# A change to a kernel

A Trainium2 kernel in raw Bass. Each change is traced through the code before it is run; then its result is given, and at the end why.

## The inputs

From the reference program:

~~~python
kernel_name = 'mk_vit_tower_d1_tok_img1024_r4_64fd41'
~~~

The reference program's inputs, by name, type and shape:

~~~text
x: float32 [4, 5, 128, 128]
L0_tok_W: float32 [320, 256]
L0_tok_gamma: float32 [256]
L0_attn_ln_w: float32 [256]
L0_attn_ln_b: float32 [256]
L0_attn_W_qkv: float32 [256, 768]
L0_attn_b_qkv: float32 [768]
L0_attn_W_proj: float32 [256, 256]
L0_attn_b_proj: float32 [256]
L0_ffn_router_w: float32 [256, 8]
L0_ffn_w_in: float32 [8, 256, 256]
L0_ffn_b_in: float32 [8, 256]
L0_ffn_w_out: float32 [8, 256, 256]
L0_ffn_b_out: float32 [8, 256]
~~~

## The kernel

This version passes the check below. Parts that the changes do not touch are left out, as marked.

~~~python
from contextlib import ExitStack
import concourse.bass as bass
from concourse import mybir
F32 = mybir.dt.float32
F32R = mybir.dt.float32r
BF16 = mybir.dt.bfloat16
U32 = mybir.dt.uint32
ALU = mybir.AluOpType
ACT = mybir.ActivationFunctionType
AX = mybir.AxisListType.X
P = 128
B, N, D, H, DH, E = 4, 256, 256, 16, 16, 8
NT = N // P
NC = D // P
KF = 107
NF = 3
EPS = 1e-5
SCALE = DH ** -0.5
Q_PIECE = [0, 0, 1, 1, 0, 2]
K_PIECE = [0, 1, 0, 1, 2, 0]
SLOTS = len(Q_PIECE)
MROW = SLOTS * DH
KSC = MROW + 3
BY_SWDGE = ((1, 0), (1, 2), (1, 5))
G = 4
def build(nc, xT, w_tok, w_attn, w_in, w_out, columns, row_params, b_out, out):
    with ExitStack() as ctx:
        def sb(name, shape, dt=F32):
            return ctx.enter_context(nc.sbuf_tensor(name, shape, dt))
        def sem(name):
            return ctx.enter_context(nc.semaphore(name))
        bank = [ctx.enter_context(nc.psum_tensor(f"bank{i}", [P, 512], F32)) for i in range(8)]
        ps_s, ps_t, ps_l1 = bank[0:2], bank[2:4], bank[4:6]
        ps_l2, ps_x = bank[6], bank[7]
        cols = sb("cols", [P, P + E + 2 * NC + 4 + E * NC])
        at = [0]
        def columns_of(n):
            at[0] += n
            return cols[:, at[0] - n:at[0]]
        ident, iota, lnw, lnb, bqk = (columns_of(n) for n in (P, E, NC, NC, 4))
        bin_ = columns_of(E * NC).rearrange("p (e c) -> p e c", c=NC)
# ... lines 42 to 54 left out
        OV, OP, OR = 4 * P, 4 * P + D, 4 * P + 2 * D
# ... lines 56 to 66 left out
        def part(a):
            used[0] += a * D
            return stage_o[:, used[0] - a * D:used[0]].rearrange("p (a n) -> p a n", a=a)
        oT, weighted = part(G), part(NT)
        acc, g = [part(NT), part(NT)], [part(NC), part(NC)]
# ... lines 72 to 118 left out
        s_lgmax, s_gate, s_gateT, s_accini, s_acc = sem("s_lgmax"), sem("s_gate"), sem("s_gateT"), sem("s_accini"), sem("s_acc")
# ... lines 120 to 125 left out
        s_wahi, s_wihi, s_wohi = sem("s_wahi"), sem("s_wihi"), sem("s_wohi")
        s_znT, s_p0, s_qkf, s_exp = sem("s_znT"), sem("s_p0"), sem("s_qkf"), sem("s_exp")
        s_oT, s_othi, s_x2hi, s_lgT, s_ex = sem("s_oT"), sem("s_othi"), sem("s_x2hi"), sem("s_lgT"), sem("s_ex")
        s_mrow, s_identb, s_warm = sem("s_mrow"), sem("s_identb"), sem("s_warm")
        s_gelu, s_ghi, s_weighted = sem("s_gelu"), sem("s_ghi"), sem("s_weighted")
        pool_own, s_ones, s_nhalf, s_rstd = sem("pool_own"), sem("s_ones"), sem("s_nhalf"), sem("s_rstd")
        s_wilo, s_wolo, s_glo = sem("s_wilo"), sem("s_wolo"), sem("s_glo")
        s_rem, s_p1, s_p2 = ([sem(f"s_{n}{i}") for i in range(2)] for n in ("rem", "p1_", "p2_"))
        def stacked(images):
            return 16 * (2 * SLOTS * images - len(BY_SWDGE))
        out_v = out.rearrange("b (t p) d -> b p t d", p=P)
        def half(bk, i):
            return bk[:, i * N:(i + 1) * N]
        def both(bk):
            return bk[:, :].rearrange("p (t n) -> p t n", n=N)
        def two(i):
            return slice(2 * i, 2 * i + 2)
        def ps_tok(b):
            return ps_l2 if b == 1 else ps_x
        def ps_qk(b, i):
            return {(0, 1): ps_l1[0], (1, 0): ps_l2}.get((b, i), ps_x)
        def ps_v(b):
            return {0: ps_l1[1], 1: ps_l2}.get(b, ps_x)
        def ps_pv(b, i):
            return (ps_s if b else ps_l1)[i]
        def ps_expert(b, e):
            return ps_x if b == B - 1 and e % 2 else ps_l2
        ps_last = [ps_x, ps_s[0]]
        def slot(st, s):
            return st[s * DH:(s + 1) * DH, :, :].rearrange("d (h m) n -> d h (m n)", m=2)
        block = ctx.enter_context(nc.Block())
        @block.sync
        def _(sp):
            def load_x(b):
                if b >= 1:
                    sp.wait_ge(s_xlo, b)
                sp.dma_start(x_raw[:], xT[:, :, b * N:(b + 1) * N]).then_inc(d_x, 16)
            def stack(b):
                if b >= 1:
                    sp.wait_ge(s_ST, H * b)
                for i, (st, table) in enumerate(((q_st, Q_PIECE), (k_st, K_PIECE))):
                    for pc in range(3):
                        if pc == 0:
                            sp.wait_ge(s_p0, 2 * b + i + 1)
                        else:
                            sp.wait_ge((s_p1, s_p2)[pc - 1][i], b + 1)
                        for s in range(SLOTS):
                            if table[s] == pc and not (b == 0 and (i, s) in BY_SWDGE):
                                sp.dma_start(slot(st, s), piece[pc][:, two(i), :]).then_inc(d_stack, 16)
            def max_rows(b, hh):
                sp.wait_ge(s_mrow, 2 * b + hh + 1)
                sp.dma_start(q_st[MROW:KSC, hh * 8:hh * 8 + 8, :], m_row[:]).then_inc(d_m[hh], 16)
            sp.dma_start(wt_raw, w_tok).then_inc(d_wt, 16)
            load_x(0)
# ... lines 180 to 202 left out
        def _(pool):
            n_own = [0]
            def link(ins):
                n_own[0] += 1
                ins.then_inc(pool_own, 1)
                pool.wait_ge(pool_own, n_own[0])
            def rsqrt(k):
                pool.wait_ge(s_mv, k + 1)
                link(pool.tensor_scalar(var_eps[:], mv[:, :, 1], EPS, None, ALU.add))
                pool.tensor_tensor(rstd[:], var_eps[:], nhalf[:], ALU.pow).then_inc(s_rstd, 1)
            def g_low(b, e):
                k = E * b + e
                pool.wait_ge(s_gelu, k + 1)
                pool.wait_ge(s_ghi, k + 1)
                if k >= 2:
                    pool.wait_ge(s_l2, k - 1)
                pool.tensor_tensor(g_lo[e % 2][:], g[e % 2][:], g_hi[e % 2][:].bitcast(F32), ALU.subtract).then_inc(s_glo, 1)
            def add_weighted(b, e):
                n_weighted[0] += 1
                pool.wait_ge(s_weighted, n_weighted[0])
                if e == 0:
                    pool.wait_ge(s_accini, b + 1)
                else:
                    pool.wait_ge(s_acc, E * b + e)
                pool.tensor_tensor(acc[b % 2][:], weighted[:], acc[b % 2][:], ALU.add).then_inc(s_acc, 1)
            def wi_low(experts, last=False):
                ins = pool.tensor_tensor(wi_lo[:, experts], wi_raw[:, experts], wi_hi[:, experts].bitcast(F32), ALU.subtract)
                if last:
                    ins.then_inc(s_wilo, 1)
            def wo_low():
                pool.tensor_tensor(wo_lo[:], wo_raw, wo_hi[:].bitcast(F32), ALU.subtract).then_inc(s_wolo, 1)
            n_weighted = [0]
            pool.memset(nhalf[:], -0.5).then_inc(s_nhalf, 1)
            pool.wait_ge(s_nhalf, 1)
            pool.memset(v_aug[:, :, :, DH:2 * DH], 1.0).then_inc(s_ones, 1)
            pool.wait_ge(s_ones, 1)
            pool.memset(k_st[MROW:KSC, :, :], 1.0).then_inc(s_ones, 1)
            pool.wait_ge(s_ones, 2)
            for i in range(3):
                rsqrt(ln_index(0, i))
            pool.wait_ge(s_wihi, 1)
            wi_low(slice(0, 4))
            rsqrt(ln_index(1, 0))
            for i, s in BY_SWDGE:
                pc = (Q_PIECE, K_PIECE)[i][s]
                if pc == 0:
                    pool.wait_ge(s_p0, i + 1)
                else:
                    pool.wait_ge((s_p1, s_p2)[pc - 1][i], 1)
                pool.dma_start(slot((q_st, k_st)[i], s), piece[pc][:, two(i), :]).then_inc(d_stack_pool, 16)
            rsqrt(ln_index(1, 1))
            rsqrt(ln_index(1, 2))
            wi_low(slice(4, E), last=True)
            pool.wait_ge(s_wohi, 1)
            wo_low()
            for t in range(B + 1):
                now, front, moe = t < B, 1 <= t < B - 1, t >= 1
                if moe:
                    g_low(t - 1, 0)
                if t >= 2:
                    add_weighted(t - 2, 7)
                if moe:
                    g_low(t - 1, 1)
                    add_weighted(t - 1, 0)
                    g_low(t - 1, 2)
                    add_weighted(t - 1, 1)
                    g_low(t - 1, 3)
                if front:
                    for i in range(3):
                        rsqrt(ln_index(t + 1, i))
                if moe:
                    g_low(t - 1, 4)
                    g_low(t - 1, 5)
                if now:
                    rsqrt(ln_index(t, 3))
                if moe:
                    g_low(t - 1, 6)
                if moe and now:
                    g_low(t - 1, 7)
        @block.scalar
        def _(act):
            act.dma_start(cols[:], columns).then_inc(d_cols, 16)
            act.dma_start(rowp[:], row_params.partition_broadcast(P)).then_inc(d_rowp, 16)
            act.dma_start(bo[:], b_out).then_inc(d_bo, 16)
            def znT_out(b):
                act.wait_ge(s_znTp, b + 1)
                if b == 0:
                    act.wait_ge(d_cols, 16)
                if b >= 1:
                    act.wait_ge(s_znlo, b)
                    act.wait_ge(s_znhi, b)
                act.activation(znT[:, 0, :], half(ps_tok(b), 0), ACT.Identity, bias=lnb[:, 0:1], scale=lnw[:, 0:1])
                act.activation(znT[:, 1, :], half(ps_tok(b), 1), ACT.Identity, bias=lnb[:, 1:2],
                               scale=lnw[:, 1:2]).then_inc(s_znT, 1)
            def qk_out(b, i):
# ... lines 298 to 301 left out
                for m in range(2):
                    last = act.activation(piece[0][:, 2 * i + m, :], half(ps_qk(b, i), m), ACT.Identity,
                                          bias=bqk[:, 2 * i + m:2 * i + m + 1])
                last.then_inc(s_p0, 1)
                for m in range(2):
                    last = act.activation(qk[:, 2 * i + m, :], half(ps_qk(b, i), m), ACT.Identity,
                                          bias=bqk[:, 2 * i + m:2 * i + m + 1])
                last.then_inc(s_qkf, 1)
            n_warm = [0]
            def load_table(func):
                if n_warm[0]:
                    act.wait_ge(s_warm, n_warm[0])
                else:
                    act.wait_ge(s_nhalf, 1)
                n_warm[0] += 1
                act.activation(warm[:], nhalf[:, 0:1], func).then_inc(s_warm, 1)
            def max_rows_out(b, hh):
                k = 2 * b + hh
                act.wait_ge(s_mT, k + 1)
                if k >= 1:
                    act.wait_ge(d_m[(k - 1) % 2], 16 * ((k - 1) // 2 + 1))
                act.activation(m_row[:], ps_x[0:3 * H // 2, 0:N], ACT.Copy).then_inc(s_mrow, 1)
            def exp(b, h):
                act.wait_ge(s_ST, H * b + h + 1)
                if b == 0 and h == 0:
                    act.wait_ge(s_wilo, 1)
                if H * b + h >= 2 * G:
                    act.wait_ge(s_pv, (H * b + h - 2 * G) // G + 1)
                act.activation(probs[:, h % (2 * G), :, :], both(ps_t[h % 2]), ACT.Exp, scale=SCALE).then_inc(s_exp, 1)
            def o_out(b):
                act.wait_ge(s_pv, G * (b + 1))
                if b == 0:
                    act.wait_ge(s_wolo, 1)
                if b >= 1:
                    act.wait_ge(s_onTp, b)
                for i in range(2):
                    last = act.activation(oT[:, 2 * i:2 * i + 2, :], both(ps_pv(b, i)), ACT.Copy)
                last.then_inc(s_oT, 1)
            def oT_high(b):
                act.wait_ge(s_onTp, b + 1)
                if b >= 1:
                    act.wait_ge(s_proj, b)
                act.activation(oT_hi[:], both(ps_s[0]), ACT.Copy).then_inc(s_othi, 1)
            def x2T_high(b):
                act.wait_ge(s_x2Tp, b + 1)
                if b >= 2:
                    act.wait_ge(s_l1, E * (b - 1))
                act.activation(x2T_hi[b % 2][:], both(ps_t[0]), ACT.Copy).then_inc(s_x2hi, 1)
            def logits(b):
                act.wait_ge(s_lgTp, b + 1)
                if b >= 1:
                    act.wait_ge(s_lgp, b)
                act.activation(lgT, ps_t[1][0:E, 0:N], ACT.Copy).then_inc(s_lgT, 1)
            def logits_exp(b):
                act.wait_ge(s_lgmax, b + 1)
                for tt in range(NT):
                    last = act.activation(ex[:, tt, :], ps_t[0][:, tt * E:(tt + 1) * E], ACT.Exp, bias=lg_max[:, tt:tt + 1])
                last.then_inc(s_ex, 1)
            def gelu(b, e):
                k = E * b + e
                act.wait_ge(s_l1, k + 1)
                if k >= 2:
                    act.wait_ge(s_glo, k - 1)
                for hc in range(NC):
                    last = act.activation(g[e % 2][:, hc, :], half(ps_l1[e % 2], hc), ACT.Gelu_apprx_tanh,
                                          bias=bin_[:, e, hc:hc + 1])
                last.then_inc(s_gelu, 1)
                act.wait_ge(s_gelu, k + 1)
                if k >= 2:
                    act.wait_ge(s_l2, k - 1)
                act.activation(g_hi[e % 2][:], g[e % 2][:], ACT.Copy).then_inc(s_ghi, 1)
            def weigh(b, e):
                act.wait_ge(s_l2, E * b + e + 1)
                if e == 0:
                    act.wait_ge(s_gate, b + 1)
                if b > 0 or e > 0:
                    act.wait_ge(s_acc, E * b + e)
                for tt in range(NT):
                    last = act.activation(weighted[:, tt, :], half(ps_expert(b, e), tt), ACT.Copy,
                                          scale=gate[b % 2][:, tt, e:e + 1])
                last.then_inc(s_weighted, 1)
            act.wait_ge(d_wa, 16)
            act.activation(wa_hi[:, :, 0:OR + E], wa_raw, ACT.Copy).then_inc(s_wahi, 1)
            act.wait_ge(d_wi, 16)
            act.activation(wi_hi[:], wi_raw, ACT.Copy).then_inc(s_wihi, 1)
            act.wait_ge(d_cols, 16)
            act.activation(ident_b[:], ident, ACT.Copy).then_inc(s_identb, 1)
            znT_out(0)
            act.wait_ge(d_wo, 16)
            act.activation(wo_hi[:], wo_raw, ACT.Copy).then_inc(s_wohi, 1)
            qk_out(0, 0)
            qk_out(0, 1)
            for t in range(B + 1):
                now, front, moe = t < B, 1 <= t < B - 1, t >= 1
                if t == 0:
                    znT_out(1)
                if moe:
                    gelu(t - 1, 0)
                if t >= 2:
                    weigh(t - 2, 7)
                if moe:
                    gelu(t - 1, 1)
                    weigh(t - 1, 0)
                if now:
                    max_rows_out(t, 0)
                if moe:
                    gelu(t - 1, 2)
                    weigh(t - 1, 1)
                    gelu(t - 1, 3)
                if moe and now:
                    load_table(ACT.Exp)
                if now:
                    for h in range(H):
                        exp(t, h)
                        if h == (1 if t else 3):
                            max_rows_out(t, 1)
                if moe and now:
                    load_table(ACT.Gelu_apprx_tanh)
                if now:
                    o_out(t)
                if moe:
                    gelu(t - 1, 4)
                if front:
                    znT_out(t + 1)
                if now:
                    oT_high(t)
                if moe:
                    gelu(t - 1, 5)
                if front:
                    qk_out(t + 1, 0)
                if moe:
                    gelu(t - 1, 6)
                if front:
                    qk_out(t + 1, 1)
                if now:
                    x2T_high(t)
                if moe:
                    gelu(t - 1, 7)
                if moe and now:
                    load_table(ACT.Exp)
                if now:
                    logits(t)
                    logits_exp(t)
                    load_table(ACT.Gelu_apprx_tanh)
        @block.vector
        def _(dve):
            n_own = [0]
            def link(ins):
                n_own[0] += 1
                ins.then_inc(dve_own, 1)
                dve.wait_ge(dve_own, n_own[0])
            def moments(src, k, meanwhile=None):
                for tt in range(NT):
                    ins = dve.bn_stats(stats[:, tt, :], src[:, tt, :])
                link(ins)
                if k >= 1:
                    dve.wait_ge(s_rstd, k)
                for tt in range(NT):
                    ins = dve.bn_aggr(mv[:, tt, :], stats[:, tt, :])
                ins.then_inc(s_mv, 1)
                if meanwhile:
                    meanwhile()
                dve.wait_ge(s_rstd, k + 1)
            def normed(dst, src):
                for tt in range(NT):
                    ins = dve.tensor_scalar(dst[:, tt, :], src[:, tt, :], mv[:, tt, 0:1], rstd[:, tt:tt + 1],
                                            ALU.subtract, ALU.mult)
                return ins
            def split_x(b):
                dve.wait_ge(d_x, 16 * (b + 1))
                if b >= 1:
                    dve.wait_ge(s_tok, b)
                link(dve.tensor_copy(x_hi[:], x_raw[:]))
                dve.tensor_tensor(x_lo[:], x_raw[:], x_hi[:].bitcast(F32), ALU.subtract).then_inc(s_xlo, 1)
            def wa_low(cols_, chunk):
                dve.wait_ge(s_wahi, 1)
                dve.tensor_tensor(wa_lo[:, chunk, cols_], wa_raw[:, chunk, cols_], wa_hi[:, chunk, cols_].bitcast(F32),
                                  ALU.subtract).then_inc(s_wa, 1)
            def first_norm(b, meanwhile=None):
                dve.wait_ge(s_tok, b + 1)
                tok = both(ps_tok(b))
                moments(tok, ln_index(b, 0), meanwhile)
                link(normed(z, tok))
                if b == 0:
                    dve.wait_ge(d_rowp, 16)
                for tt in range(NT):
                    ins = dve.tensor_tensor(h0[:, tt, :], z[:, tt, :], gam, ALU.mult)
                link(ins)
            def later_norms(b, meanwhile=(None, None)):
                moments(h0, ln_index(b, 1), meanwhile[0])
                link(normed(z, h0))
                moments(z, ln_index(b, 2), meanwhile[1])
                if b >= 1:
                    dve.wait_ge(s_znTp, b)
                if b >= 2:
                    dve.wait_ge(s_x2Tp, b - 1)
                normed(zn, z).then_inc(s_zn, 1)
            def residual(b):
                dve.wait_ge(s_zn, b + 1)
                link(dve.tensor_tensor(z[:], z[:], h0[:], ALU.add))
                for tt in range(NT):
                    ins = dve.tensor_tensor(resid[b % 2][:, tt, :], z[:, tt, :], bp, ALU.add)
                ins.then_inc(s_resid, 1)
                dve.wait_ge(s_resid, b + 1)
            def zn_split(b):
                dve.wait_ge(s_znT, b + 1)
                if b >= 1:
                    dve.wait_ge(s_vp, b)
                dve.tensor_copy(znT_hi[:], znT[:]).then_inc(s_znhi, 1)
                dve.wait_ge(s_znhi, b + 1)
                dve.tensor_tensor(znT_lo[:], znT[:], znT_hi[:].bitcast(F32), ALU.subtract).then_inc(s_znlo, 1)
# ... lines 513 to 526 left out
            def second_qk_out(i):
                dve.wait_ge(s_qkp, 2 + i + 1)
                dve.wait_ge(d_stack, stacked(1))
                for dst, done in ((piece[0], s_p0), (qk, s_qkf)):
                    for m in range(2):
                        ins = dve.tensor_scalar(dst[:, 2 * i + m, :], half(ps_qk(1, i), m),
                                                bqk[:, 2 * i + m:2 * i + m + 1], None, ALU.add)
                    ins.then_inc(done, 1)
            def v_out(b):
                dve.wait_ge(s_vp, b + 1)
                if b == 0:
                    dve.wait_ge(s_ones, 2)
                    dve.wait_ge(d_rowp, 16)
                if b >= 1:
                    dve.wait_ge(s_pv, G * b)
                for tt in range(NT):
                    ins = dve.tensor_tensor(v_aug[:, tt, :, 0:DH],
                                            half(ps_v(b), tt).rearrange("p (h d) -> p h d", d=DH),
                                            bv.rearrange("p (h d) -> p h d", d=DH), ALU.add)
                ins.then_inc(s_vaug, 1)
            def head_max(b, h):
                dve.wait_ge(s_S, H * b + h + 1)
                dve.tensor_reduce(neg_max[:, :, h], both(ps_s[h % 2]), AX, ALU.max, negate=True).then_inc(s_max, 1)
            def max_piece(b, hh, i):
                k = 2 * b + hh
                whole, pc = neg_max[:, :, 8 * hh:8 * hh + 8], m_piece[hh]
                if i == 0:
                    dve.wait_ge(s_max, H * b + 8 * hh + 8)
                    if b >= 1:
                        dve.wait_ge(s_mT, k - 1)
                    ins = dve.tensor_copy(pc[:, :, 0, :], whole)
                else:
                    dve.wait_ge(s_mp, 4 * k + i)
                if i == 1:
                    ins = dve.tensor_tensor(m_rem[:], whole, pc[:, :, 0, :], ALU.subtract)
                if i == 2:
                    ins = dve.tensor_copy(pc[:, :, 1, :], m_rem[:])
                if i == 3:
                    ins = dve.tensor_tensor(pc[:, :, 2, :], m_rem[:], pc[:, :, 1, :], ALU.subtract)
                ins.then_inc(s_mp, 1)
            def add_expert(b, e):
                k = E * b + e
                dve.wait_ge(s_l2, k + 1)
                a = acc[b % 2]
                if e == 0:
                    dve.wait_ge(s_accini, b + 1)
                else:
                    dve.wait_ge(s_acc, k)
                for tt in range(NT):
                    ins = dve.scalar_tensor_tensor(out=a[:, tt, :], in0=half(ps_expert(b, e), tt), scalar=gate[b % 2][:, tt, e:e + 1],
                                                   in1=a[:, tt, :], op0=ALU.mult, op1=ALU.add)
                ins.then_inc(s_acc, 1)
            def last_g_low():
                dve.wait_ge(s_ghi, E * B)
                dve.wait_ge(s_l2, E * B - 2)
                dve.tensor_tensor(g_lo[1][:], g[1][:], g_hi[1][:].bitcast(F32), ALU.subtract).then_inc(s_glo_last, 1)
            def last_add():
                dve.wait_ge(s_acc, E * B - 1)
                a = acc[(B - 1) % 2]
                for tt in range(NT):
                    dve.wait_ge(s_l2, E * B + tt)
                    dve.scalar_tensor_tensor(out=a[:, tt, :], in0=half(ps_last[tt], 0),
                                             scalar=gate[(B - 1) % 2][:, tt, E - 1:E], in1=a[:, tt, :],
                                             op0=ALU.mult, op1=ALU.add).then_inc(s_acc, 1)
            def normalise(b):
                dve.wait_ge(s_oTp, b + 1)
                heads = [ps_t[tt][:, :].rearrange("p (h d) -> p h d", d=2 * DH) for tt in range(NT)]
                for tt in range(NT):
                    ins = dve.reciprocal(o_rs[:, tt, :], heads[tt][:, :, DH])
                link(ins)
                for tt in range(NT):
                    ins = dve.tensor_tensor(o_n[:, tt, :].rearrange("p (h d) -> p h d", d=DH), heads[tt][:, :, 0:DH],
                                            o_rs[:, tt, :].unsqueeze(2).to_broadcast([P, H, DH]), ALU.mult)
                ins.then_inc(s_on, 1)
            def oT_low(b):
                dve.wait_ge(s_othi, b + 1)
                dve.tensor_tensor(oT_lo[:], both(ps_s[0]), oT_hi[:].bitcast(F32), ALU.subtract).then_inc(s_otlo, 1)
            def attn_out(b, meanwhile):
                h1 = acc[b % 2]
                dve.wait_ge(s_proj, b + 1)
                if b >= 2:
                    dve.wait_ge(d_out, 16 * (b - 1))
                dve.tensor_tensor(h1[:], both(ps_s[1]), resid[b % 2][:], ALU.add).then_inc(s_h1, 1)
                dve.wait_ge(s_h1, b + 1)
                moments(h1, ln_index(b, 3), meanwhile)
                dve.wait_ge(s_znTp, min(b + 2, B))
                if b >= 1:
                    dve.wait_ge(s_x2Tp, b)
                normed(x2, h1).then_inc(s_x2, 1)
            def x2T_low(b):
                dve.wait_ge(s_x2hi, b + 1)
                dve.tensor_tensor(x2T_lo[b % 2][:], both(ps_t[0]), x2T_hi[b % 2][:].bitcast(F32),
                                  ALU.subtract).then_inc(s_x2lo, 1)
            def logits_max(b):
                dve.wait_ge(s_lgp, b + 1)
                lg = ps_t[0][:, 0:NT * E].rearrange("p (t e) -> p t e", e=E)
                dve.tensor_reduce(lg_max[:], lg, AX, ALU.max, negate=True).then_inc(s_lgmax, 1)
# ... lines 624 to 643 left out
            def gates_transposed(b):
                dve.wait_ge(s_gTp, b + 1)
                dve.tensor_copy(gateT, ps_t[1][0:E, 0:N]).then_inc(s_gateT, 1)
            def first_acc(b):
                dve.wait_ge(s_bo, b + 1)
                dve.tensor_tensor(acc[b % 2][:], both(ps_t[0]), acc[b % 2][:], ALU.add).then_inc(s_accini, 1)
# ... lines 650 to 656 left out
            link(dve.memset(wa_hi[:, :, OR + E:OR + P].bitcast(F32), 0.0))
            link(dve.memset(wa_lo[:, :, OR + E:OR + P].bitcast(F32), 0.0))
            first_norm(0, lambda: wa_low(slice(0, OV), slice(0, 1)))
            later_norms(0, (lambda: wa_low(slice(0, OV), slice(1, 2)), lambda: split_x(1)))
            residual(0)
            wa_low(slice(OV, OR + E), slice(0, NC))
            zn_split(0)
            first_norm(1)
            pieces(0, 0)
            pieces(0, 1)
            v_out(0)
            later_norms(1, (None, lambda: (head_max(0, 0), head_max(0, 1))))
            for t in range(B + 1):
                now, front, moe = t < B, 1 <= t < B - 1, t >= 1
                def heads(h, t=t):
                    if t == 1:
                        h = h + 8 if h < 8 else H
                    if t < B and h < H:
                        head_max(t, h)
                        head_max(t, h + 1)
                if t == 1:
                    for i in range(4):
                        max_piece(1, 0, i)
                if t:
                    heads(0)
                heads(2)
                if moe:
                    gates_transposed(t - 1)
                heads(4)
                if moe:
                    first_acc(t - 1)
                heads(6)
                for i in range(4):
                    if now and t != 1:
                        max_piece(t, 0, i)
                    if t < B and t != 1:
                        head_max(t, 8 + i)
                heads(12)
                heads(14)
                if now:
                    for i in range(4):
                        max_piece(t, 1, i)
                if moe:
                    add_expert(t - 1, 2)
                if front:
                    first_norm(t + 1)
                    later_norms(t + 1)
                    residual(t + 1)
                if t == 0:
                    zn_split(1)
                    residual(1)
                    for i in range(2):
                        second_qk_out(i)
                        pieces(1, i)
                if t + 2 < B:
                    split_x(t + 2)
                if t == 0:
                    v_out(1)
                if now:
                    normalise(t)
                if moe:
                    add_expert(t - 1, 3)
                if front:
                    zn_split(t + 1)
                if now:
                    oT_low(t)
                if moe:
                    add_expert(t - 1, 4)
                if now:
                    attn_out(t, (lambda b=t + 1: pieces(b, 0)) if front else (lambda: head_max(1, 0)) if t == 0 else None)
                if t == 0:
                    head_max(1, 1)
                if moe:
                    add_expert(t - 1, 5)
                if front:
                    pieces(t + 1, 1)
# ... lines 733 to 737 left out
                if moe and now:
                    add_expert(t - 1, 6)
                if front:
                    v_out(t + 1)
# ... lines 742 to 750 left out
            last_g_low()
            add_expert(B - 1, 6)
            last_add()
        @block.tensor
        def _(pe):
            def product(o, pairs):
                for i, (w, x) in enumerate(pairs):
                    mm = pe.matmul(o, w, x, start=(i == 0), stop=(i == len(pairs) - 1))
                return mm
            def three(w_hi, w_lo, x_hi_, x_lo_):
                return [(w_hi, x_hi_), (w_lo, x_hi_), (w_hi, x_lo_)]
            def tok(b):
                if b == 0:
                    pe.wait_ge(s_half, 2)
                else:
                    pe.wait_ge(s_xlo, b + 1)
                if b >= 2:
                    pe.wait_ge(s_mrow, 2 * b)
                for tt in range(NT):
                    c = slice(tt * P, (tt + 1) * P)
                    for i, (x, w) in enumerate(((x_hi, wt_hi), (x_hi, wt_lo), (x_lo, wt_hi))):
# ... lines 772 to 775 left out
                        for c3 in range(NF):
                            mm = pe.matmul(half(ps_tok(b), tt), x[:, c3, c], w[:, c3, :],
                                           start=(i + c3 == 0), stop=(i == 2 and c3 == NF - 1))
                mm.then_inc(s_tok, 1)
            def zn_transposes(b):
                pe.wait_ge(s_zn, b + 1)
                if b == 0:
                    pe.wait_ge(d_cols, 16)
                for c in range(NC):
                    for tt in range(NT):
                        mm = pe.transpose(ps_tok(b)[:, c * N + tt * P:c * N + (tt + 1) * P],
                                          zn[:, tt, c * P:(c + 1) * P], ident)
                mm.then_inc(s_znTp, 1)
            def qk_product(b, i):
                if i == 0:
                    pe.wait_ge(s_znhi, b + 1)
                    pe.wait_ge(s_znlo, b + 1)
                    if b == 0:
                        pe.wait_ge(s_wa, 2)
                elif b == 1:
                    pe.wait_ge(s_mrow, 2)
                elif b >= 2:
                    pe.wait_ge(s_qkf, 2 * b + 1)
                for m in range(2):
                    cs = slice((2 * i + m) * P, (2 * i + m + 1) * P)
                    mm = product(half(ps_qk(b, i), m), [
                        pr for c in range(NC)
                        for pr in three(wa_hi[:, c, cs], wa_lo[:, c, cs], znT_hi[:, c, :], znT_lo[:, c, :])])
                mm.then_inc(s_qkp, 1)
            def v_product(b):
# ... lines 806 to 811 left out
                for tt in range(NT):
                    t_ = slice(tt * P, (tt + 1) * P)
                    mm = product(half(ps_v(b), tt), [
                        pr for c in range(NC)
                        for pr in three(znT_hi[:, c, t_], znT_lo[:, c, t_], wa_hi[:, c, OV:OP], wa_lo[:, c, OV:OP])])
                mm.then_inc(s_vp, 1)
            def scores(b, h):
                if h == 0:
                    pe.wait_ge(d_stack, stacked(b + 1))
                    if b == 0:
                        pe.wait_ge(d_stack_pool, 16 * len(BY_SWDGE))
                    if b >= 1:
                        pe.wait_ge(s_h1, b)
                if H * b + h >= 2:
                    pe.wait_ge(s_max, H * b + h - 1)
                for tt in range(NT):
                    mm = pe.matmul(half(ps_s[h % 2], tt), q_st[0:MROW, h, tt * P:(tt + 1) * P],
                                   k_st[0:MROW, h, :], start=True, stop=True)
                mm.then_inc(s_S, 1)
            def max_transposes(b, hh):
# ... lines 832 to 834 left out
                if hh == 1:
                    pe.wait_ge(s_mrow, 2 * b + 1)
                elif b < 2:
                    pe.wait_ge(s_qkf, 3 * b + 1)
                else:
                    pe.wait_ge(s_vaug, b + 1)
                for tt in range(NT):
                    mm = pe.matmul(ps_x[0:3 * H // 2, tt * P:(tt + 1) * P],
                                   m_piece[hh][:, tt, :, :].rearrange("p r h -> p (r h)"), ident_b[:],
                                   start=True, stop=True)
                mm.then_inc(s_mT, 1)
            def scores_t(b, h):
# ... lines 847 to 854 left out
                for tt in range(NT):
                    mm = pe.matmul(half(ps_t[h % 2], tt), k_st[0:KSC, h, tt * P:(tt + 1) * P],
                                   q_st[0:KSC, h, :], start=True, stop=True)
                mm.then_inc(s_ST, 1)
            def pv(b, gr):
                pe.wait_ge(s_exp, H * b + G * (gr + 1))
                if gr == 0:
                    pe.wait_ge(s_vaug, b + 1)
                    if b == 0:
                        pe.wait_ge(s_qkf, 2)
                    else:
                        pe.wait_ge(s_max, H * (b + 1))
                for tt in range(NT):
# ... lines 868 to 873 left out
            def o_transposes(b):
                pe.wait_ge(s_oT, b + 1)
                pe.wait_ge(s_exp, H * (b + 1))
                for tt in range(NT):
                    for gr in range(G):
                        mm = pe.transpose(ps_t[tt][:, gr * P:(gr + 1) * P], oT[:, gr, tt * P:(tt + 1) * P], ident)
                mm.then_inc(s_oTp, 1)
            def on_transposes(b):
                pe.wait_ge(s_on, b + 1)
                for c in range(NC):
                    for tt in range(NT):
                        mm = pe.transpose(ps_s[0][:, c * N + tt * P:c * N + (tt + 1) * P],
                                          o_n[:, tt, c * P:(c + 1) * P], ident)
                mm.then_inc(s_onTp, 1)
            def projection(b):
                pe.wait_ge(s_othi, b + 1)
                pe.wait_ge(s_otlo, b + 1)
                for tt in range(NT):
                    t_ = slice(tt * P, (tt + 1) * P)
                    mm = product(half(ps_s[1], tt), [
                        pr for c in range(NC)
                        for pr in three(oT_hi[:, c, t_], oT_lo[:, c, t_], wa_hi[:, c, OP:OR], wa_lo[:, c, OP:OR])])
                mm.then_inc(s_proj, 1)
            def x2_transposes(b):
                pe.wait_ge(s_x2, b + 1)
                for c in range(NC):
                    for tt in range(NT):
                        mm = pe.transpose(ps_t[0][:, c * N + tt * P:c * N + (tt + 1) * P],
                                          x2[:, tt, c * P:(c + 1) * P], ident)
                mm.then_inc(s_x2Tp, 1)
            def router(b):
                pe.wait_ge(s_x2hi, b + 1)
                pe.wait_ge(s_x2lo, b + 1)
                rt = slice(OR, OR + P)
                product(ps_t[1][:, 0:N], [
                    pr for c in range(NC)
                    for pr in three(wa_hi[:, c, rt], wa_lo[:, c, rt], x2T_hi[b % 2][:, c, :], x2T_lo[b % 2][:, c, :])
                ]).then_inc(s_lgTp, 1)
            def logits_transposes(b):
                pe.wait_ge(s_lgT, b + 1)
                for tt in range(NT):
                    mm = pe.transpose(ps_t[0][:, tt * E:(tt + 1) * E], lgT[:, tt * P:(tt + 1) * P], ident[0:E, 0:E])
                mm.then_inc(s_lgp, 1)
            def gate_transposes(b):
                pe.wait_ge(s_gate, b + 1)
                for tt in range(NT):
                    mm = pe.transpose(ps_t[1][0:E, tt * P:(tt + 1) * P], gate[b % 2][:, tt, :], ident)
                mm.then_inc(s_gTp, 1)
            def b_out_product(b):
                pe.wait_ge(s_gateT, b + 1)
                if b == 0:
                    pe.wait_ge(d_bo, 16)
                for tt in range(NT):
                    mm = pe.matmul(half(ps_t[0], tt), gateT[:, tt * P:(tt + 1) * P], bo[:], start=True, stop=True)
                mm.then_inc(s_bo, 1)
            def layer1(b, e):
                k = E * b + e
                if k == 0:
                    pe.wait_ge(s_wilo, 1)
                    pe.wait_ge(s_oT, 1)
                if k >= 2:
                    pe.wait_ge(s_gelu, k - 1)
                for hc in range(NC):
                    hs = slice(hc * P, (hc + 1) * P)
                    mm = product(half(ps_l1[e % 2], hc), [
                        pr for c in range(NC)
                        for pr in three(wi_hi[:, e, c, hs], wi_lo[:, e, c, hs],
                                        x2T_hi[b % 2][:, c, :], x2T_lo[b % 2][:, c, :])])
                mm.then_inc(s_l1, 1)
            def layer2(b, e):
                k = E * b + e
                pe.wait_ge(s_ghi, k + 1)
                if k == 0:
                    pe.wait_ge(s_wolo, 1)
                    pe.wait_ge(s_vaug, 2)
                last = k == E * B - 1
                pending = k - 2 if b == B - 1 and e >= 2 else k - 1
                if pending >= 0:
                    if pending % E in BY_POOL:
                        pe.wait_ge(s_weighted, weighted_before(pending) + 1)
                    else:
                        pe.wait_ge(s_acc, pending + 1)
                for tt in range(NT):
                    t_ = slice(tt * P, (tt + 1) * P)
                    o = half(ps_last[tt], 0) if last else half(ps_expert(b, e), tt)
                    for i, (hc, w) in enumerate([(hc, w) for w in (wo_hi, wo_lo) for hc in range(NC)]):
                        pe.matmul(o, g_hi[e % 2][:, hc, t_], w[:, e, hc, :], start=(i == 0), stop=False)
                    if last:
                        pe.wait_ge(s_glo_last, 1)
                    else:
                        pe.wait_ge(s_glo, k + 1)
                    for hc in range(NC):
                        mm = pe.matmul(o, g_lo[e % 2][:, hc, t_], wo_hi[:, e, hc, :], start=False, stop=(hc == NC - 1))
                    if last or tt == NT - 1:
                        mm.then_inc(s_l2, 1)
            tok(0)
            zn_transposes(0)
            tok(1)
            qk_product(0, 0)
            qk_product(0, 1)
            v_product(0)
            for t in range(B + 1):
                now, front, moe = t < B, 1 <= t < B - 1, t >= 1
                def heads(h, t=t):
                    if t == 1:
                        h = h + 8 if h < 8 else H
                    if t < B and h < H:
                        scores(t, h)
                        scores(t, h + 1)
                if t != 1:
                    heads(0)
                if t >= 2:
                    layer1(t - 1, 0)
                    layer1(t - 1, 1)
                if t == 1:
                    heads(0)
                    max_transposes(1, 0)
                    layer2(0, 0)
                heads(2)
                if t == 0:
                    zn_transposes(1)
                if t == 1:
                    layer1(0, 2)
                if moe:
                    gate_transposes(t - 1)
                heads(4)
                if moe:
                    b_out_product(t - 1)
                heads(6)
                if t >= 2:
                    layer2(t - 1, 0)
                heads(8)
                if t >= 2:
                    layer1(t - 1, 2)
                heads(10)
                if moe:
                    layer2(t - 1, 1)
                if now and t != 1:
                    max_transposes(t, 0)
                heads(12)
                if moe:
                    layer1(t - 1, 3)
                heads(14)
                if moe and not now:
                    layer2(t - 1, 2)
                if now:
                    for pair in range(H // 2):
                        scores_t(t, 2 * pair)
                        scores_t(t, 2 * pair + 1)
                        if pair == 0 and moe:
                            layer2(t - 1, 2)
                        if pair == (0 if t else 1):
                            max_transposes(t, 1)
                        if pair == 0 and moe:
                            layer1(t - 1, 4)
                        if pair == 1 and front:
                            tok(t + 1)
                        if pair in (2, 4) and t == 0:
                            qk_product(1, (2, 4).index(pair))
                        if pair == 4 and moe:
                            layer1(t - 1, 5)
                        if pair in (3, 5, 7):
                            pv(t, pair // 2 - 1)
                    pv(t, G - 1)
                    if t == 0:
                        v_product(1)
                if moe and not now:
                    layer1(t - 1, 4)
                if moe:
                    layer2(t - 1, 3)
                if moe and not now:
                    layer1(t - 1, 5)
                if now:
                    o_transposes(t)
                if front:
                    zn_transposes(t + 1)
                if moe:
                    layer1(t - 1, 6)
                if now:
                    on_transposes(t)
                if moe:
                    layer2(t - 1, 4)
                if front:
                    qk_product(t + 1, 0)
                if now:
                    projection(t)
                if moe and not now:
                    layer1(t - 1, 7)
                if moe:
                    layer2(t - 1, 5)
                if front:
                    qk_product(t + 1, 1)
                if moe and now:
                    layer1(t - 1, 7)
                if t == 0:
                    scores(1, 0)
                    scores(1, 1)
                if now:
                    x2_transposes(t)
                if t == 0:
                    scores(1, 2)
                    scores(1, 3)
                if front:
                    v_product(t + 1)
                if moe and now:
                    layer2(t - 1, 6)
                if now:
                    router(t)
                if t == 0:
                    scores(1, 4)
                if now:
                    logits_transposes(t)
                if t == 0:
                    layer1(0, 0)
                    scores(1, 5)
                    scores(1, 6)
                    layer1(0, 1)
                    scores(1, 7)
                if moe and not now:
                    layer2(t - 1, 6)
                if moe:
                    layer2(t - 1, 7)
BY_POOL = (0, 1, 7)
def weighted_before(k):
    return sum(j % E in BY_POOL for j in range(k))
def ln_index(b, i):
    if i < 3:
        return i if b == 0 else 3 + 4 * (b - 1) + i
    return 3 + 4 * b + (3 if b + 1 < B else 0)
def kernel(x, L0_tok_W, L0_tok_gamma, L0_attn_ln_w, L0_attn_ln_b, L0_attn_W_qkv, L0_attn_b_qkv,
           L0_attn_W_proj, L0_attn_b_proj, L0_ffn_router_w, L0_ffn_w_in, L0_ffn_b_in, L0_ffn_w_out,
           L0_ffn_b_out):
    import numpy as np
    import concourse.bacc as bacc
    from concourse.bass_utils import run_bass_kernel_spmd
    f = lambda a: np.asarray(a)
    patches = f(x).reshape(B, 5, 16, 8, 16, 8).transpose(1, 3, 5, 0, 2, 4).reshape(320, B * N)
    def chunks(a):
        padded = np.zeros((KF * NF, a.shape[1]), a.dtype)
        padded[:320] = a
        return padded.reshape(NF, KF, -1).transpose(1, 0, 2)
    def rows(a):
        return a.reshape(NC, P, -1).transpose(1, 0, 2)
    wqkv, bqkv = f(L0_attn_W_qkv), f(L0_attn_b_qkv)
    order = lambda a: a.reshape(-1, 2, 8, 2, DH).transpose(0, 1, 3, 4, 2)
    f32 = np.float32
    arrays = {
        "xT": chunks(patches),
        "w_tok": chunks(f(L0_tok_W)),
        "w_attn": np.concatenate([rows(order(wqkv[:, :2 * D]).reshape(D, 4 * P)), rows(wqkv[:, 2 * D:]),
                                  rows(f(L0_attn_W_proj)), rows(f(L0_ffn_router_w))], 2).reshape(P, -1),
        "w_in": f(L0_ffn_w_in).reshape(E, NC, P, D).transpose(2, 0, 1, 3).reshape(P, -1),
        "w_out": f(L0_ffn_w_out).reshape(E, NC, P, D).transpose(2, 0, 1, 3),
        "columns": np.concatenate([
            np.eye(P, dtype=f32), np.tile(np.arange(E, dtype=f32), (P, 1)),
# ... lines 1129 to 1133 left out
    }
    nc = bacc.Bacc("TRN2", target_bir_lowering=False, num_devices=1)
    ins, args = {}, []
    for name, a in arrays.items():
        ins[name + "_dram"] = np.ascontiguousarray(a)
        args.append(nc.dram_tensor(name + "_dram", a.shape, mybir.dt.from_np(a.dtype), kind="ExternalInput").ap())
    args.append(nc.dram_tensor("out_dram", (B, N, D), F32, kind="ExternalOutput").ap())
    build(nc, *args)
    r = run_bass_kernel_spmd(nc, [ins], core_ids=[0])
    return r.results[0]["out_dram"]
~~~

## The check

Each version is built for the chip and then run in the instruction-level simulator with its race detector on. The run must end, and the outputs must be finite and agree with the reference within bounds. A version can fail by a data race, a semaphore race, a deadlock, NaN or inf, wrong values, a read of memory that it has not written, or a refusal by the build. The simulator fills memory that was never written with NaN and refuses most reads of bytes that still belong to an earlier tile. The race detector takes semaphore waits and drains, with what follows from them, as order. Queue order serves between TensorE's matmuls and transposes, except in the row-tile case below; on another engine it does not order a compute instruction's write after an earlier compute instruction's read, whatever the distance. It also counts as data races, when nothing orders them, two engines on one PSUM bank and 32-partition quadrant, reads included; two matmuls from different row tiles of one tiling mode into one bank and quadrant; and two Pool instructions in which different Q7 cores both read or both write the same 16 partitions, the cores being counted from each operand's start partition. A wait on an engine's compute instruction covers its earlier compute instructions. Most reads of SBUF or PSUM bytes last written under another tensor's name are refused, padding included.

## Change 1, to the kernel above

~~~diff
--- before.py
+++ after.py
@@ -149,7 +149,9 @@
         def ps_pv(b, i):
             return (ps_s if b else ps_l1)[i]
         def ps_expert(b, e):
-            return ps_x if b == B - 1 and e % 2 else ps_l2
+            return ps_x if E * b + e >= SPARE_X and e % 2 else ps_l2
+        def ps_hidden(b, e):
+            return (*ps_l1, ps_s[1])[e % 3] if b == B - 1 else ps_l1[e % 2]
         ps_last = [ps_x, ps_s[0]]
         def slot(st, s):
             return st[s * DH:(s + 1) * DH, :, :].rearrange("d (h m) n -> d h (m n)", m=2)
@@ -263,9 +265,11 @@
                     add_weighted(t - 2, 7)
                 if moe:
                     g_low(t - 1, 1)
-                    add_weighted(t - 1, 0)
+                    if now:
+                        add_weighted(t - 1, 0)
                     g_low(t - 1, 2)
-                    add_weighted(t - 1, 1)
+                    if now:
+                        add_weighted(t - 1, 1)
                     g_low(t - 1, 3)
                 if front:
                     for i in range(3):
@@ -363,7 +367,7 @@
                 if k >= 2:
                     act.wait_ge(s_glo, k - 1)
                 for hc in range(NC):
-                    last = act.activation(g[e % 2][:, hc, :], half(ps_l1[e % 2], hc), ACT.Gelu_apprx_tanh,
+                    last = act.activation(g[e % 2][:, hc, :], half(ps_hidden(b, e), hc), ACT.Gelu_apprx_tanh,
                                           bias=bin_[:, e, hc:hc + 1])
                 last.then_inc(s_gelu, 1)
                 act.wait_ge(s_gelu, k + 1)
@@ -401,12 +405,14 @@
                     weigh(t - 2, 7)
                 if moe:
                     gelu(t - 1, 1)
-                    weigh(t - 1, 0)
+                    if now:
+                        weigh(t - 1, 0)
                 if now:
                     max_rows_out(t, 0)
                 if moe:
                     gelu(t - 1, 2)
-                    weigh(t - 1, 1)
+                    if now:
+                        weigh(t - 1, 1)
                     gelu(t - 1, 3)
                 if moe and now:
                     load_table(ACT.Exp)
@@ -437,10 +443,10 @@
                     x2T_high(t)
                 if moe:
                     gelu(t - 1, 7)
-                if moe and now:
-                    load_table(ACT.Exp)
                 if now:
                     logits(t)
+                    if moe:
+                        load_table(ACT.Exp)
                     logits_exp(t)
                     load_table(ACT.Gelu_apprx_tanh)
         @block.vector
@@ -696,6 +702,9 @@
                 if now:
                     for i in range(4):
                         max_piece(t, 1, i)
+                if moe and not now:
+                    add_expert(t - 1, 0)
+                    add_expert(t - 1, 1)
                 if moe:
                     add_expert(t - 1, 2)
                 if front:
@@ -931,11 +940,13 @@
                 if k == 0:
                     pe.wait_ge(s_wilo, 1)
                     pe.wait_ge(s_oT, 1)
-                if k >= 2:
+                if b == B - 1 and e >= 2:
+                    pe.wait_ge(s_gelu, k - 2)
+                elif k >= 2:
                     pe.wait_ge(s_gelu, k - 1)
                 for hc in range(NC):
                     hs = slice(hc * P, (hc + 1) * P)
-                    mm = product(half(ps_l1[e % 2], hc), [
+                    mm = product(half(ps_hidden(b, e), hc), [
                         pr for c in range(NC)
                         for pr in three(wi_hi[:, e, c, hs], wi_lo[:, e, c, hs],
                                         x2T_hi[b % 2][:, c, :], x2T_lo[b % 2][:, c, :])])
@@ -947,9 +958,9 @@
                     pe.wait_ge(s_wolo, 1)
                     pe.wait_ge(s_vaug, 2)
                 last = k == E * B - 1
-                pending = k - 2 if b == B - 1 and e >= 2 else k - 1
-                if pending >= 0:
-                    if pending % E in BY_POOL:
+                pending = k - 2 if k > SPARE_X else k - 1
+                if pending >= 0 and k != SPARE_X:
+                    if by_pool(pending):
                         pe.wait_ge(s_weighted, weighted_before(pending) + 1)
                     else:
                         pe.wait_ge(s_acc, pending + 1)
@@ -996,6 +1007,8 @@
                     layer1(0, 2)
                 if moe:
                     gate_transposes(t - 1)
+                if t == B:
+                    layer1(t - 1, 2)
                 heads(4)
                 if moe:
                     b_out_product(t - 1)
@@ -1003,7 +1016,7 @@
                 if t >= 2:
                     layer2(t - 1, 0)
                 heads(8)
-                if t >= 2:
+                if 2 <= t < B:
                     layer1(t - 1, 2)
                 heads(10)
                 if moe:
@@ -1068,6 +1081,8 @@
                 if t == 0:
                     scores(1, 0)
                     scores(1, 1)
+                if False:
+                    layer2(t - 1, 6)
                 if now:
                     x2_transposes(t)
                 if t == 0:
@@ -1093,9 +1108,12 @@
                     layer2(t - 1, 6)
                 if moe:
                     layer2(t - 1, 7)
+SPARE_X = E * (B - 2) + 3
 BY_POOL = (0, 1, 7)
+def by_pool(k):
+    return k % E in BY_POOL and k < E * (B - 1)
 def weighted_before(k):
-    return sum(j % E in BY_POOL for j in range(k))
+    return sum(by_pool(j) for j in range(k))
 def ln_index(b, i):
     if i < 3:
         return i if b == 0 else 3 + 4 * (b - 1) + i
~~~

### Trace

1. Diff, in order.
- `ps_expert`: odd experts with k = E*b+e >= SPARE_X move to `ps_x`.
- `ps_hidden`: image 3 rotates over bank 4, bank 5 and `ps_s[1]` (bank 1).
- Pool: `add_weighted(t-1, 0)` and `(t-1, 1)` only if `now`.
- ACT `gelu`: reads `ps_hidden`.
- ACT: `weigh(t-1, 0/1)` only if `now`; the Exp table load moves behind `logits`.
- DVE: new `add_expert(3, 0)` and `add_expert(3, 1)` at t = 4, which increment `s_acc`.
- PE `layer1`: for image 3, e >= 2, waits for `s_gelu` k-2 and writes `ps_hidden`.
- PE `layer2`: new `pending` rule.
- PE order: `layer1(3,2)` moves before `b_out_product(3)`; an `if False` block is dead.
- Module: SPARE_X = 8*2+3 = 19, `by_pool`, `weighted_before`.

2. Is `ps_x` free for k = 19 (b=2, e=3), where `k != SPARE_X` drops the wait? `layer2(2,3)` is issued at t=3 after all of `pv(3, ...)`. The last `ps_x` writers before it are `max_transposes(3,0/1)`, read by ACT in `max_rows_out(3,0/1)`. The latter is issued after `exp(3,1)`, and `pv(3,3)` waits `s_exp` 64, which covers it. The DVE read of `ps_v(3)` = `ps_x` is covered by `pv`'s `pe.wait_ge(s_vaug, b + 1)`. The bank is free, and t=3 is not `front`, so nothing else of image 4 enters it.

3. Output banks by hand:
- k=18: `ps_l2`, pending 17, a Pool expert, `s_weighted`.
- k=20: `ps_l2`, pending 18, `s_acc` 19.
- k=21: `ps_x`, pending 19, `s_acc` 20.
- k=22: pending 20. k=23: `ps_x`, pending 21, `s_acc` 22.
- k=24: `ps_l2`, pending 22, `s_acc` 23.
- k=25: `ps_x`, pending 23; `by_pool(23)` is true. `weighted_before(23)` counts 0,1,7,8,9,15,16,17 = 8, so `s_weighted` 9, which is `weigh(2,7)`, the ninth.
- k=26: pending 24, now DVE's, `s_acc` 25.
- k=31: `ps_last`, pending 29, `s_acc` 30; `ps_x` was last read for 29. `ps_s[0]` is not in the hidden rotation.

Each write comes after the reader of the same bank, and the readers use the same `ps_expert`.

4. Hidden banks for image 3:
- k=24: bank 4, `s_gelu` 23, covering k=22.
- k=25: bank 5, `s_gelu` 24, covering k=23.
- k=26: `ps_s[1]`. Its last reader is DVE's `both(ps_s[1])` in `attn_out(3)`. PE has passed `pe.wait_ge(s_x2, 4)`, which follows `s_h1` 4 on DVE.
- k=27: bank 4, `s_gelu` 25, covering 24.
- k=28: bank 5, 26, covering 25. k=29: `ps_s[1]`, 27, covering 26.
- k=30: bank 4, 28, covering 27. k=31: bank 5, 29, covering 28.

No bank is overwritten before its gelu. Two halves of 256 fp32 fill exactly one 2 KiB bank.

5. Can moving `layer1(3,2)` cause a hang? It waits only for `s_gelu` 24, i.e. `gelu(2,7)` of t=3. `gelu(3,2)` wants `s_glo` 25 and `s_l2` 25, from `g_low(3,0)` and `layer2(3,0)`, neither of which needs `gelu(3,2)`. `layer2(3,2)` wants `s_acc` 25: Pool's add for (2,7) and DVE's add for (3,0). DVE reaches the latter after `first_acc(3)`, whose PE product is already issued. No cycle.

6. Does the Exp table move matter? `logits` uses Copy and `logits_exp` still follows the load. `load_table` keeps its own `s_warm` chain with an unchanged number of calls. Harmless for values.

7. Are the weighted counts consistent? ACT produces (0,1) at t=1, then 7,0,1 at t=2 and t=3, then only 7 at t=4: nine. Pool consumes in the same sequence with `n_weighted` up to 9. They match.

8. The new DVE adds. `add_expert(3,0)` takes `if e == 0: dve.wait_ge(s_accini, b + 1)`, so `s_accini` 4, plus `s_l2` 25. It does not wait for `s_acc` 24. It ends in `ins.then_inc(s_acc, 1)`. The 24th increment is meant to come from Pool's `add_weighted(2,7)`, also at t=4. Before the change, (3,0) was Pool's own add, behind (2,7) on Pool, and `weigh(3,0)` additionally waited for `s_acc` 24. Both are gone. Does anything else order the two?

9. Follow `s_l2` 25 backwards. `layer2(3,0)` waits `s_ghi` 25, i.e. `gelu(3,0)`, which ACT issues before `weigh(2,7)`. It waits `s_glo` 25, i.e. `g_low(3,0)`, which Pool issues before `add_weighted(2,7)`. It waits `s_acc` 23, the DVE add of (2,6). PE's `s_weighted` 9 wait sits only in `layer2(3,1)`, later in its order. The `s_accini` chain (`s_gate`, `s_gTp`, `s_gateT`, `s_bo`) has no printed link to Pool's add either. DVE can thus raise `s_acc` from 23 to 24 while Pool is still adding expert 7 of image 2 into `acc[0]`.

10. Which waits can be misled? `add_expert(3,1)` and `layer2(3,2)` wait for 25, which needs both increments, so their data is safe, though either engine's increment may be the one that meets the value. The dangerous value is 24 = E*3, image 2 complete. The output DMA of image 2 lies in left-out lines of the sync block, so its wait is not printed. `acc[b % 2]` and `d_out` show that a finished accumulator is stored, and `s_acc` is the semaphore that Pool's final add increments. A wait for 24 there could be met by DVE's increment for image 3.

11. Is the data itself in conflict between the adds? Image 2 uses `acc[0]` and `gate[0]`, image 3 uses `acc[1]` and `gate[1]`; the banks are `ps_x` for k=23 and `ps_l2` for k=24. No direct data race between them. New operands are legal: one PSUM tensor input per `scalar_tensor_tensor`, as the Trainium skill's PSUM page requires. Between DVE's adds for 0, 1 and 2, `s_acc` 25 and 26 order them.

12. Weighing: PSUM rotation and values hold, and no deadlock appears. The fault is that `s_acc` gets unordered increments from Pool (2,7) and DVE (3,0), so a wait for 24, and the meeting of 25, can be served by different increments. An early store of `acc[0]` would be its consequence as a data race, but the semaphore fault is met first. The remaining doubt is the unprinted store wait. The forecast is a semaphore race.

Verdict before the run: it fails with a semaphore race (chance of passing: 15 in 100).

### Result

The version failed with a semaphore race.

~~~text
SemaphoreRace: DVE (I-1795) increments semaphore 133:s_acc from 24 to 25 and is not ordered after SP (I-157)'s wait for it >= 24, which can be met by Pool (I-370) (incremented it to 24) and also by this update: on hardware the wait may pass after either.
~~~

## Trying a fix

Steps 8 to 10 found this fault. In the message, Pool I-370 fits `add_weighted(2, 7)`, raising `s_acc` to 24, and DVE I-1795 fits `add_expert(3, 0)`, raising it from 24 to 25; SP I-157 is the unprinted wait for 24. The repair must put DVE's increment behind Pool's, by a wait for `k` = 24.

~~~diff
--- before.py
+++ after.py
@@ -577,6 +577,5 @@
                 if e == 0:
                     dve.wait_ge(s_accini, b + 1)
-                else:
-                    dve.wait_ge(s_acc, k)
+                dve.wait_ge(s_acc, k)
                 for tt in range(NT):
                     ins = dve.scalar_tensor_tensor(out=a[:, tt, :], in0=half(ps_expert(b, e), tt), scalar=gate[b % 2][:, tt, e:e + 1],
~~~

DVE's first add of image 3 now waits for 24, so its increment follows every increment that the SP wait counts. Pool's add needs `weigh(2, 7)`, which needs `s_l2` 24, `s_acc` 23 and the earlier `gelu(3, 0)`; none needs DVE's new add, so no cycle appears. Later DVE adds already waited for `k`. What remains is a second fault in the rotated banks or in left-out lines that the first one hid. Chance of passing: 90 in 100.

The patched version passed the check.

The run confirms that a wait for `k` in `add_expert(3, 0)` ends the reported race and that no deadlock or further fault shows; the patched version was not run on a chip. The patch cures the fault and keeps the whole change. It gives up only the overlap of DVE's add for (3, 0) with Pool's for (2, 7). No other printed call of `add_expert` has e = 0, so no second place needs mending. The "must" in the try is too strict: ordering DVE's increment after SP's wait for 24 would also have been safe.

## Why change 1 failed

The deciding rule is the check's: for a wait for at least a count, an increment that the wait did not count is safe if it is ordered after the wait or after the increments that the wait counted. DVE's was ordered after neither. Before the change, Pool's queue and the wait for 24 in `weigh(3, 0)` kept (3, 0) behind (2, 7).

On a chip, where the engines run independently unless a semaphore orders them, SP could store `acc[0]` before Pool's last add; not run.

The trace in hindsight. Steps 8 to 10 decided it, and they hold. Step 10 rested on left-out lines for the SP wait, and the message confirms that wait for 24. Step 9 could say only "no printed link", since the gates code is left out; the message settles that no order comes from there. The meeting of 25, named in steps 10 and 12, is not what the message reports: it needs both increments. The early store of `acc[0]` was not reported as a race. The patched version leaves the bank rotation of steps 2 to 4 untouched, and it passed.

To carry over. When an accumulate step moves to another engine but still increments a shared counting semaphore, check, for each wait for the boundary value, that the new engine's first increment is ordered either after that wait or after the increments that the wait counts, the old engine's last one included, especially where the first step of a new image waits on a different semaphore and a third engine waits for the boundary value.
